# Reordering of the hand-over from the expert stage to the second MLP: tile 18 branch, flag computation and first-block normalisation waits

A Trainium2 kernel in raw Bass, reviewed for correctness before it was run.

## The reference

~~~python
import numpy as np
import jax
import jax.numpy as jnp
def _softmax(x, axis=-1):
    return jax.nn.softmax(x, axis=axis)
def _gelu(x):
    return jax.nn.gelu(x, approximate=True)
def _silu(x):
    return jax.nn.silu(x)
def _sigmoid(x):
    return jax.nn.sigmoid(x)
def _layernorm(x, axis=-1, eps=1e-05):
    m = jnp.mean(x, axis=axis, keepdims=True)
    v = jnp.var(x, axis=axis, keepdims=True)
    return (x - m) / jnp.sqrt(v + eps)
def _scatter_add(tgt, idx, src, axis=0):
    return tgt.at[idx].add(src)
def _segment_sum(src, seg, n):
    return jax.ops.segment_sum(src, seg, n)
kernel_name = 'mk_flamingo_gated_d1_seqx_r4_55e778'
def setup_inputs(seed: int=0):
    np.random.seed(seed)
    _w = jnp.asarray
    def _rec_inputs():
        import jax
        import jax.numpy as jnp
        _rk = jax.random.key(seed)
        x = -0.000125 + 0.9999 * jax.random.normal(jax.random.fold_in(_rk, 1), (4, 512, 512), jnp.float32)
        _lenS = 512 - jax.random.randint(jax.random.fold_in(_rk, 7), (4,), 0, max(1, 512 // 4) + 1, jnp.int32)
        _lenS2 = 512 - jax.random.randint(jax.random.fold_in(_rk, 8), (4,), 0, max(1, 512 // 4) + 1, jnp.int32)
        itok_BxS_13_99985 = jax.random.randint(jax.random.fold_in(_rk, 11), (4, 512), 13, 99986, jnp.int32)
        _ctx_2048P = jax.random.normal(jax.random.fold_in(_rk, 12), (4, 16, 512), jnp.float32)
        _ctx_2048c = jax.random.dirichlet(jax.random.fold_in(_rk, 512), 0.3 * jnp.ones((16,), jnp.float32), (4, 512))
        _ctx_2048t = jnp.einsum('bsk,bkd->bsd', _ctx_2048c, _ctx_2048P)
        _ctx_2048t = _ctx_2048t * jax.lax.rsqrt(jnp.mean(jnp.square(_ctx_2048t)) + 1e-12) * 0.953939
        ctx_2048 = 6.82029e-06 + 0.0200006 * (_ctx_2048t + 0.3 * jax.random.normal(jax.random.fold_in(_rk, 612), (4, 512, 512), jnp.float32))
        _g = jax.random.normal(jax.random.fold_in(_rk, 9001), (2, 1), jnp.float32)
        _g = jnp.sign(_g) * jnp.maximum(jnp.abs(_g), 1.0) + (_g == 0) * 1.0
        g_xattn = _g[0]
        g_ffn = _g[1]
        return (x, itok_BxS_13_99985, ctx_2048, g_xattn, g_ffn)
    x, itok_BxS_13_99985, ctx_2048, g_xattn, g_ffn = _rec_inputs()
    def _L0_xattn_setup():
        import jax, jax.numpy as jnp
        import numpy as np
        B, S, D = (4, 1024, 512)
        E = 4
        F = 2048 // E
        VOCAB = 25000
        key = jax.random.key(seed)
        k1, k2, k3, k4, k5 = jax.random.split(key, 5)
        hidden_states = jax.random.normal(k1, (B, S, D), dtype=jnp.float32)
        token_ids = jax.random.randint(k2, (B, S), 0, VOCAB, dtype=jnp.int64)
        Wg = jax.random.normal(k3, (E, F, D), dtype=jnp.float32) * 0.02
        Wu = jax.random.normal(k4, (E, F, D), dtype=jnp.float32) * 0.02
        Wd = jax.random.normal(k5, (E, D, F), dtype=jnp.float32) * 0.02
        return {'hidden_states': hidden_states, 'token_ids': token_ids, 'Wg': Wg, 'Wu': Wu, 'Wd': Wd}
    _L0_xattn_all = _L0_xattn_setup()
    _L0_xattn_in = {k: v for k, v in _L0_xattn_all.items() if k in ()}
    del _L0_xattn_all
    def _L0_ffn_setup():
        import jax, jax.numpy as jnp
        import numpy as np
        HIDDEN = 512
        INTER = 1408
        B, S = (2, 512)
        def _ternary(key, shape):
            return jax.random.randint(key, shape, -1, 2).astype(jnp.float32)
        key = jax.random.key(seed)
        ks = jax.random.split(key, 7)
        x = jax.random.normal(ks[0], (B, S, HIDDEN), dtype=jnp.float32)
        gate_w = _ternary(ks[1], (INTER, HIDDEN))
        up_w = _ternary(ks[2], (INTER, HIDDEN))
        down_w = _ternary(ks[3], (HIDDEN, INTER))
        gate_s = jax.random.uniform(ks[4], (INTER,), minval=0.01, maxval=0.1, dtype=jnp.float32)
        up_s = jax.random.uniform(ks[5], (INTER,), minval=0.01, maxval=0.1, dtype=jnp.float32)
        down_s = jax.random.uniform(ks[6], (HIDDEN,), minval=0.01, maxval=0.1, dtype=jnp.float32)
        return {'x': x, 'gate_w': gate_w, 'up_w': up_w, 'down_w': down_w, 'gate_s': gate_s, 'up_s': up_s, 'down_s': down_s}
    _L0_ffn_all = _L0_ffn_setup()
    _L0_ffn_in = {k: v for k, v in _L0_ffn_all.items() if k in ('gate_w', 'up_w', 'down_w', 'gate_s', 'up_s', 'down_s')}
    del _L0_ffn_all
    return {'x': x, 'itok_BxS_13_99985': itok_BxS_13_99985, 'ctx_2048': ctx_2048, 'g_xattn': g_xattn, 'g_ffn': g_ffn, 'L0_ffn_gate_w': _L0_ffn_in['gate_w'], 'L0_ffn_up_w': _L0_ffn_in['up_w'], 'L0_ffn_down_w': _L0_ffn_in['down_w'], 'L0_ffn_gate_s': _L0_ffn_in['gate_s'], 'L0_ffn_up_s': _L0_ffn_in['up_s'], 'L0_ffn_down_s': _L0_ffn_in['down_s']}
def reference(x, itok_BxS_13_99985, ctx_2048, g_xattn, g_ffn, L0_ffn_gate_w, L0_ffn_up_w, L0_ffn_down_w, L0_ffn_gate_s, L0_ffn_up_s, L0_ffn_down_s):
    import jax
    import jax.numpy as jnp
    def _L0_xattn_ref(hidden_states, token_ids, Wg, Wu, Wd):
        import jax, jax.numpy as jnp
        import numpy as np
        B, S, D = (4, 1024, 512)
        E = 4
        F = 2048 // E
        VOCAB = 25000
        tokens_per_expert = VOCAB // E
        tid = jnp.clip(token_ids, 0, VOCAB - 1)
        expert_ids = jnp.minimum(tid // tokens_per_expert, E - 1)
        out = jnp.zeros_like(hidden_states)
        for e in range(E):
            g = jax.nn.silu(jnp.einsum('bsd,fd->bsf', hidden_states, Wg[e]))
            u = jnp.einsum('bsd,fd->bsf', hidden_states, Wu[e])
            y = jnp.einsum('bsf,df->bsd', g * u, Wd[e])
            out = jnp.where((expert_ids == e)[..., None], y, out)
        return out
    def _L0_ffn_ref(x, gate_w, up_w, down_w, gate_s, up_s, down_s):
        import jax, jax.numpy as jnp
        import numpy as np
        HIDDEN = 512
        INTER = 1408
        B, S = (2, 512)
        def _ternary(key, shape):
            return jax.random.randint(key, shape, -1, 2).astype(jnp.float32)
        b, s, h = x.shape
        xf = x.reshape(b * s, h)
        g = jnp.einsum('th,ih->ti', xf, gate_w) * gate_s
        u = jnp.einsum('th,ih->ti', xf, up_w) * up_s
        hdn = jax.nn.silu(g) * u
        out = jnp.einsum('ti,hi->th', hdn, down_w) * down_s
        return out.reshape(b, s, -1)
    x = x + jnp.tanh(g_xattn[0]) * _L0_xattn_ref(_layernorm(x, axis=-1), itok_BxS_13_99985, ctx_2048, ctx_2048, ctx_2048)
    x = x + jnp.tanh(g_ffn[0]) * _L0_ffn_ref(_layernorm(x, axis=-1), L0_ffn_gate_w, L0_ffn_up_w, L0_ffn_down_w, L0_ffn_gate_s, L0_ffn_up_s, L0_ffn_down_s)
    return x
_drawn_inputs = setup_inputs
def setup_inputs(seed=0):
    import zlib
    import numpy as np
    out = dict(_drawn_inputs(seed))
    spreads = {}
    factors = {}
    for name, (base, spread) in spreads.items():
        noise = np.random.default_rng([zlib.crc32(name.encode()), seed]).standard_normal(out[name].shape)
        drawn = base * np.exp(spread * noise) if base else spread * noise
        out[name] = jnp.asarray(drawn.astype(out[name].dtype))
    for name, factor in factors.items():
        out[name] = (out[name] * factor).astype(out[name].dtype)
    return out
~~~

## The kernel before

This version passed the check below.

Parts that the change does not touch are left out, as marked.

~~~python
from contextlib import ExitStack
import concourse.bass as bass
from concourse import mybir
from concourse.bass import ds
F32 = mybir.dt.float32
F32R = mybir.dt.float32r
FP16 = mybir.dt.float16
I32 = mybir.dt.int32
U32 = mybir.dt.uint32
ALU = mybir.AluOpType
ACT = mybir.ActivationFunctionType
AX = mybir.AxisListType.X
P = 128
TOKENS = 2048
D = 512
KC = D // P
EXPERTS = 4
VOCAB = 25000
PER_EXPERT = VOCAB // EXPERTS
TILES = TOKENS // P
STEPS = TILES + EXPERTS - 1
CT = TOKENS // P
INTER = 1408
IC = INTER // P
BLOCK = 4
BLOCKS = TILES // BLOCK
PIECE = INTER // 2
PIECES = 2 * KC * 2
RING = 6
ROWS = 8
RAWS = 4
EPS = 1e-5
LO_BITS = (1 << 12) - 1
PASSES = [(0, 0), (1, 0), (0, 1)]
CTX_WORDS = EXPERTS * KC * 2 * D
XBUF_WORDS = BLOCK * 2 * D
PREP_AT = {5: 0, 6: 1, 7: 2, 8: 3}
# ... lines 38 to 41 left out
def build(nc, x, ids, ctxT, g_x, g_f, guT, dwT, gate_s, up_s, down_s, out):
    scratch = nc.dram_tensor("x1_rows", [2 * TOKENS + STEPS * P, D], F32).ap()
# ... lines 44 to 47 left out
    with ExitStack() as ctx:
        def sb(name, shape, dt):
            return ctx.enter_context(nc.sbuf_tensor(name, shape, dt))
        def psum(name):
            return ctx.enter_context(nc.psum_tensor(name, [P, D], F32))
        def sem(name):
            return ctx.enter_context(nc.semaphore(name))
# ... lines 55 to 79 left out
        oidx = sb("oidx", [P, TILES], U32)
        tiles = sb("tiles", [1, 2, STEPS], I32)
        inow = sb("inow", [P, 2], U32)
        hp = [nc.alloc_sbuf_tensor_at(f"hp{n}", [P, 2, D], F32R, offset=at) for n, at in enumerate(
# ... lines 84 to 93 left out
        def rt(name, shape, dt):
# ... lines 95 to 97 left out
            at = route_at[0]
            route_at[0] = (at + count * (2 if dt == FP16 else 4) + 31) // 32 * 32
            assert route_at[0] <= wgu_base + wgu_bytes - ctx_in_bytes
            return nc.alloc_sbuf_tensor_at(name, shape, dt, offset=at)
# ... lines 102 to 133 left out
        table = rt("table", [P, 3, STEPS], F32)
        empty = rt("empty", [P, 2, STEPS], F32)
        owner = rt("owner", [1, 4, STEPS], F32)
        bank = [psum(f"bank{n}") for n in range(8)]
        z_ps, y_ps, g_ps, u_ps = bank[0], bank[1], bank[0], bank[1]
        acc_ps = bank[2:6]
        xt_ps, ht_ps = bank[6], bank[7]
        def hslot(c):
            return hp[2 if c == IC - 1 else c % 2]
        def xbuf(b):
            base = CTX_WORDS - XBUF_WORDS * (b % 2)
            return work[:, ds(base, XBUF_WORDS)]
        def xpart(b, u, s):
            base = CTX_WORDS - XBUF_WORDS * (b % 2)
            return work[:, ds(base + (2 * u + s) * D, D)]
        def hpart(s):
            return work[:, CTX_WORDS + (2 + s) * D:CTX_WORDS + (3 + s) * D]
        def ctx_w(e, c, s):
# ... lines 152 to 154 left out
        names = """ids_in small_in consts route_pe route_sb route_step tables_ready
            piece_landed piece_hi piece_lo down_hi down_lo x_landed stored rows_a rows_b
            bn_parts bn_mv var_ready rstd_ready xn_ready xt_done xhi_ready xlo_ready
            z_done y_done silu_ready h_ready ht_done hhi_ready hlo_ready u_done d_done rows_ready
            scaled gates_ready dsb_ready ctx_hi ctx_lo out_stored index_now held
            check_landed bits_done sums_done loose_step loose_ready loose_counted flag_ready
            acc_done oidx_ready table_loaded""".split()
        S = {n: sem(n) for n in names}
# ... lines 163 to 165 left out
        def hold(eng):
            eng.sem_inc(S["held"])
        block = ctx.enter_context(nc.Block())
        @block.sync
        def _(sp):
# ... lines 171 to 194 left out
            def next_piece(q):
# ... lines 196 to 200 left out
                piece(*at)
            with sp.Fori(RAWS, RAWS + IC - 2) as q:
                next_piece(q)
                c, c_before, c_checked = sp.snap(q - 2), sp.snap(16 * (q - 2)), sp.snap(q - 2)
# ... lines 205 to 208 left out
                check_row(c)
            with sp.Fori(RAWS + IC - 2, PIECES) as q:
                next_piece(q)
            def load_rows(b):
# ... lines 213 to 234 left out
        def _(pool):
            pool.memset(half[:, :], -0.5).then_inc(S["consts"], 1)
            pool.memset(ident[:, :], 0.0).then_inc(S["consts"], 1)
            pool.memset(ones16[:, :], 1.0).then_inc(S["consts"], 1)
# ... lines 239 to 241 left out
            pool.affine_select(out=tri[:, :], in_=ones16[:, :], compare_op=ALU.is_gt, fill=0.0,
                               base=0, pattern=[[1, P]], channel_multiplier=-1).then_inc(S["consts"], 1)
            exact = dict(allow_small_or_imprecise_dtypes=True)
            pool.iota(iota_p[:, :], pattern=[[1, P]], base=0, channel_multiplier=0, **exact)\
                .then_inc(S["consts"], 1)
# ... lines 247 to 253 left out
            def gather(at, index):
                pool.indirect_dma_start(
                    rows[:, at, :], None, x, bass.IndirectOffsetOnAxis(ap=index, axis=0))\
                    .then_inc(S["x_landed"], 16)
            def store(at, index):
                pool.indirect_dma_start(
                    scratch, bass.IndirectOffsetOnAxis(ap=index, axis=0), rows[:, at, :], None)\
                    .then_inc(S["stored"], 16)
            def inverse_std(m):
                pool.wait_ge(S["var_ready"], m + 1)
                pool.tensor_tensor(rstd[:, 0:1], ve[:, 0:1], half[:, :], ALU.pow)\
                    .then_inc(S["rstd_ready"], 1)
            def first_inverse_std(t):
                pool.wait_ge(S["var_ready"], STEPS + t + 2)
                pool.tensor_tensor(rstd[:, 1 + t:3 + t], ve[:, 1 + t:3 + t],
                                   half[:, :].to_broadcast([P, 2]), ALU.pow).then_inc(S["rstd_ready"], 2)
            pool.wait_ge(S["tables_ready"], 1)
            for k in range(5):
# ... lines 272 to 274 left out
                if k >= 1:
                    inverse_std(k - 1) if k <= 2 else None
            inverse_std(2)
            inverse_std(3)
            pool.wait_ge(S["x_landed"], 16 * 5)
            gather(ring_slot(5), gidx[:, 5:6])
            pool.wait_ge(S["rows_ready"], 1)
            store(ring_slot(0), sidx[:, 0:1])
            with pool.Fori(0, 2) as i:
                for j in range(RING):
                    k = 2 + RING * i + j
# ... lines 286 to 292 left out
                    gather(ring_slot(2 + j + 4), inow[:, 0:1])
                    pool.wait_ge(S["rows_ready"], k)
                    hold(pool)
                    store(ring_slot(2 + j - 1), inow[:, 1:2])
            for k in range(14, STEPS + 1):
# ... lines 298 to 305 left out
                pool.wait_ge(S["stored"], 16 * (k - 1))
                pool.wait_ge(S["rows_ready"], k)
                store(ring_slot(k - 1), sidx[:, k - 1:k])
            pool.wait_ge(S["oidx_ready"], 1)
            for b in range(BLOCKS):
# ... lines 311 to 313 left out
                for u in range(BLOCK):
                    n, t = BLOCK * b + u, (u + 2) % BLOCK
                    pool.wait_ge(S["rows_ready"], STEPS + n + 1)
                    if b + 1 < BLOCKS:
                        if n:
                            pool.wait_ge(S["out_stored"], 16 * n)
                        done = S["out_stored"]
                    else:
                        done = last_stored[t]
                    pool.indirect_dma_start(
                        out, bass.IndirectOffsetOnAxis(ap=oidx[:, BLOCK * b + t:BLOCK * b + t + 1], axis=0),
                        rows[:, row_slot(b, t), :], None).then_inc(done, 16)
        @block.scalar
        def _(act):
            act.wait_ge(S["consts"], 1)
            act.activation(gg[:, 0:1], half[:, :], ACT.Silu).then_inc(S["table_loaded"], 1)
            for e in range(EXPERTS):
                act.wait_ge(ctx_landed[e], 16)
# ... lines 332 to 335 left out
            def x_hi(m, b, u, turned=xt_ps):
                act.wait_ge(S["xt_done"], m + 1)
                act.activation(xpart(b, u, 0), turned[:, :], ACT.Copy).then_inc(S["xhi_ready"], 1)
            def h_hi(k):
                act.wait_ge(S["ht_done"], k + 1)
                act.activation(hpart(0), ht_ps[:, :], ACT.Copy).then_inc(S["hhi_ready"], 1)
            def silu(k):
                act.wait_ge(S["z_done"], k + 1)
                act.activation(sh[:, :], z_ps[:, :], ACT.Silu).then_inc(S["silu_ready"], 1)
            def piece_hi(q):
                act.wait_ge(S["piece_landed"], 16 * (q + 1))
# ... lines 347 to 354 left out
            x_hi(1, 0, 0)
            with act.Fori(1, PIECES + 1) as k:
                h_hi(k - 1)
                piece_hi(k - 1)
# ... lines 359 to 364 left out
            h_hi(17)
            x_hi(19, 0, 2, bank[2])
            x_hi(20, 0, 3, bank[3])
            silu(18)
            h_hi(18)
            x_hi(21, 0, 0, bank[4])
            act.wait_ge(S["y_done"], STEPS)
            x_hi(22, 0, 1, bank[5])
            def down_hi(c):
                act.wait_ge(down_landed[c % 4], 16 * (c // 4 + 1))
                act.activation(down_w(c, 0), rows[:, 2 + c % 4, :], ACT.Copy).then_inc(S["down_hi"], 1)
            def chunk(b, c):
                n = STEPS + IC * b + c
                act.wait_ge(S["z_done"], n + 1)
                act.wait_ge(S["hlo_ready"], n)
                act.activation(sh[:, :], g_ps[:, :], ACT.Silu, scale=gs[:, 0, c:c + 1])\
                   .then_inc(S["silu_ready"], 1)
                act.wait_ge(S["h_ready"], n + 1)
                act.activation(hslot(c)[:, 0, :], sh[:, :], ACT.Copy).then_inc(S["hhi_ready"], 1)
            def mlp_block(b, first=False, last=False):
                for c in range(IC):
                    chunk(b, c)
                    if first:
                        for d in range(3 * c, min(3 * c + 3, IC)):
                            down_hi(d)
                    if c - 1 in PREP_AT and not last:
                        t = PREP_AT[c - 1]
                        x_hi(STEPS + BLOCK * (b + 1) + t, b + 1, (t + 2) % BLOCK)
            mlp_block(0, first=True)
            with act.Fori(1, BLOCKS - 1) as b:
                mlp_block(b)
            mlp_block(BLOCKS - 1, last=True)
        @block.vector
        def _(dve):
# ... lines 399 to 408 left out
            for e in range(1, EXPERTS):
                ins = dve.tensor_scalar(at_least[:, e, :], ids_f[:, :], float(PER_EXPERT * e), None,
                                        ALU.is_ge)
            then(ins)
# ... lines 413 to 418 left out
            dve.wait_ge(S["route_pe"], 1)
            then(dve.tensor_copy(before[:, :, :].rearrange("p a e -> p (a e)"), bank[2][:, 0:2 * EXPERTS]))
            then(dve.tensor_scalar(pad_i[:, :], before[:, 1, :], float(P - 1), None, ALU.add))
            then(dve.tensor_scalar(pad_i[:, :], pad_i[:, :], -P, None, ALU.bitwise_and))
            then(dve.tensor_copy(pad[:, :], pad_i[:, :]))
            dve.tensor_tensor_scan(pad_end[:, :], ones_f[:, 0:EXPERTS], pad[:, :], 0.0, ALU.mult, ALU.add)
# ... lines 425 to 443 left out
            then(dve.tensor_copy(place_i[:, 1, :], rank[:, :]))
            dve.tensor_scalar(low_i[:, :, :], place_i[:, :, :], P - 1, None, ALU.bitwise_and)
            then(dve.tensor_scalar(high_i[:, :, :], place_i[:, :, :], 7, None, ALU.logical_shift_right))
            dve.tensor_copy(low[:, :, :], low_i[:, :, :])
            then(dve.tensor_copy(high[:, :, :], high_i[:, :, :]))
# ... lines 449 to 457 left out
            dve.tensor_tensor(is_high[:, :, 2, :], is_high[:, :, 0, :], per(rank[:, :], STEPS), ALU.mult)\
               .then_inc(S["route_sb"], 1)
            dve.tensor_scalar(owner[:, 0, :], tile_at[:, :], pad_end[0:1, 0:1], None, ALU.is_ge)
            then(dve.tensor_scalar(owner[:, 1, :], tile_at[:, :], pad_end[0:1, 1:2], None, ALU.is_ge))
            then(dve.tensor_tensor(owner[:, 0, :], owner[:, 0, :], owner[:, 1, :], ALU.add))
            then(dve.scalar_tensor_tensor(out=owner[:, 2, :], in0=tile_at[:, :],
                                          scalar=pad_end[0:1, 2:3], in1=owner[:, 0, :],
                                          op0=ALU.is_ge, op1=ALU.add))
            then(dve.tensor_scalar(owner[:, 3, :], tile_at[:, :], pad_end[0:1, 3:4], None, ALU.is_ge))
            dve.tensor_copy(tiles[:, :, :], owner[:, 2:4, :])
            dve.wait_ge(S["route_pe"], 2)
            then(dve.tensor_copy(table[:, :, :].rearrange("p a k -> p (a k)"), bank[3][:, 0:3 * STEPS]))
            dve.tensor_copy(gidx[:, :], table[:, 1, :])
            then(dve.tensor_scalar(empty[:, 0, :], table[:, 0, :], -1.0, 1.0, ALU.mult, ALU.add))
            then(dve.tensor_tensor(empty[:, 1, :], empty[:, 0, :], dump[:, :], ALU.mult))
            dve.tensor_tensor(sidx[:, :], empty[:, 1, :], table[:, 2, :], ALU.add)\
               .then_inc(S["tables_ready"], 1)
            dve.memset(low_bits, 0).then_inc(S["bits_done"], 1)
            def ctx_lo(n):
                dve.wait_ge(S["ctx_hi"], n + 1)
                dve.tensor_tensor(ctx_w(n // KC, n % KC, 1), ctx_in[:, n // KC, n % KC, :],
                                  ctx_w(n // KC, n % KC, 0).bitcast(F32), ALU.subtract)\
                   .then_inc(S["ctx_lo"], 1)
            def stats(m, at):
                dve.bn_stats(bn[:, 0, :], rows[:, ds(at, 1), :]).then_inc(S["bn_parts"], 1)
                dve.wait_ge(S["bn_parts"], m + 1)
                hold(dve)
                dve.bn_aggr(mv[:, 0, :], bn[:, 0, :]).then_inc(S["bn_mv"], 1)
                dve.wait_ge(S["bn_mv"], m + 1)
                dve.tensor_scalar(ve[:, 0:1], mv[:, 0, 1:2], EPS, None, ALU.add)\
                   .then_inc(S["var_ready"], 1)
            def norm(m, at):
                dve.wait_ge(S["rstd_ready"], m + 1)
                dve.wait_ge(S["xt_done"], m) if not isinstance(m, int) or m else None
                dve.tensor_scalar(xn[:, :], rows[:, ds(at, 1), :], mv[:, 0, 0:1], rstd[:, 0:1],
                                  ALU.subtract, ALU.mult).then_inc(S["xn_ready"], 1)
            def first_stats(t):
                m = STEPS + t
                for i in range(2):
                    dve.bn_stats(bn[:, i, :], rows[:, row_slot(0, t + i), :]).then_inc(S["bn_parts"], 1)
                for i in range(2):
                    dve.wait_ge(S["bn_parts"], m + i + 1)
                    dve.bn_aggr(mv[:, 1 + t + i, :], bn[:, i, :]).then_inc(S["bn_mv"], 1)
                dve.wait_ge(S["bn_mv"], m + 2)
                dve.tensor_scalar(ve[:, 1 + t:3 + t], mv[:, 1 + t:3 + t, 1], EPS, None, ALU.add)\
                   .then_inc(S["var_ready"], 2)
            def first_norm(t):
                m = STEPS + t
                dve.wait_ge(S["rstd_ready"], m + 1)
                dve.wait_ge(S["xt_done"], m if t == 1 else m - 1)
                dve.tensor_scalar((tmp, xn)[t % 2][:, :], rows[:, row_slot(0, t), :],
                                  mv[:, 1 + t, 0:1], rstd[:, 1 + t:2 + t],
                                  ALU.subtract, ALU.mult).then_inc(S["xn_ready"], 1)
            def x_lo(m, b, u, turned=xt_ps):
                dve.wait_ge(S["xhi_ready"], m + 1)
                dve.tensor_tensor(xpart(b, u, 1), turned[:, :], xpart(b, u, 0).bitcast(F32), ALU.subtract)\
                   .then_inc(S["xlo_ready"], 1)
            def landed(k):
                dve.wait_ge(S["x_landed"], 16 * (k + 1))
            def hidden(k):
                dve.wait_ge(S["silu_ready"], k + 1)
                dve.tensor_tensor(sh[:, :], z_ps[:, :], sh[:, :], ALU.mult).then_inc(S["h_ready"], 1)
            def h_lo(k):
                dve.wait_ge(S["hhi_ready"], k + 1)
                dve.tensor_tensor(hpart(1), ht_ps[:, :], hpart(0).bitcast(F32), ALU.subtract)\
                   .then_inc(S["hlo_ready"], 1)
            def update(k):
                at = ring_slot(k)
                dve.wait_ge(S["y_done"], k + 1)
                dve.scalar_tensor_tensor(out=rows[:, ds(at, 1), :], in0=y_ps[:, :].unsqueeze(1),
                                         scalar=tg[:, 0:1], in1=rows[:, ds(at, 1), :],
                                         op0=ALU.mult, op1=ALU.add).then_inc(S["rows_ready"], 1)
            def piece_lo(q):
                dve.wait_ge(S["piece_hi"], q + 1)
                at = ds(q % 2 * PIECE, PIECE)
                dve.tensor_tensor(wgu[:, ds(q // 2, 1), 1, at], raw[:, ds(q % RAWS, 1), :],
                                  wgu[:, ds(q // 2, 1), 0, at].bitcast(F32), ALU.subtract)\
                   .then_inc(S["piece_lo"], 1)
            def check(c):
                dve.wait_ge(S["check_landed"], 16 * (c + 1))
                dve.wait_ge(S["bits_done"], c + 1)
                dve.scalar_tensor_tensor(out=low_bits.unsqueeze(1), in0=checked[:, ds(c % 2, 1), :],
                                         scalar=LO_BITS, in1=low_bits.unsqueeze(1),
                                         op0=ALU.bitwise_and, op1=ALU.bitwise_or)\
                   .then_inc(S["bits_done"], 1)
            def step(k):
                h_lo(k - 1)
                norm(k + 1, ring_slot(k + 1))
                landed(k + 2)
                stats(k + 2, ring_slot(k + 2))
                piece_lo(k - 1)
                hidden(k)
                x_lo(k + 1, 0, 0)
                update(k - 1)
            for n in range(5):
# ... lines 553 to 557 left out
            for n in range(6, 9):
                ctx_lo(n)
            x_lo(0, 0, 0)
            for n in range(9, EXPERTS * KC):
                ctx_lo(n)
# ... lines 563 to 572 left out
            hidden(0)
            x_lo(1, 0, 0)
            dve.wait_ge(S["gates_ready"], 1)
            dve.tensor_scalar(dsb[:, :], dsb[:, :], tg[:, 1:2], None, ALU.mult).then_inc(S["dsb_ready"], 1)
            dve.wait_ge(S["route_pe"], 3)
            dve.tensor_copy(oidx[:, :], bank[4][:, 0:TILES]).then_inc(S["oidx_ready"], 1)
            with dve.Fori(1, IC + 1) as k:
                step(k)
                check(k - 1)
            dve.wait_ge(S["bits_done"], IC + 1)
            dve.tensor_reduce(loose[:, 1:2], low_bits, AX, ALU.max).then_inc(S["loose_step"], 1)
            with dve.Fori(IC + 1, PIECES + 1) as k:
                step(k)
            h_lo(16)
            norm(18, ring_slot(18))
            dve.wait_ge(S["rows_a"], 16)
            first_stats(0)
            hidden(17)
            x_lo(18, 0, 0)
            dve.wait_ge(S["loose_step"], 1)
            first_norm(0)
            first_norm(1)
            dve.wait_ge(S["sums_done"], PIECES)
            dve.tensor_reduce(loose[:, 0:1], lo_sums[:, :], AX, ALU.add).then_inc(S["loose_step"], 1)
            update(16)
            dve.wait_ge(S["loose_step"], 2)
            dve.tensor_tensor(loose[:, 2:3], loose[:, 0:1], loose[:, 1:2], ALU.add)\
               .then_inc(S["loose_step"], 1)
            h_lo(17)
            dve.wait_ge(S["loose_step"], 3)
            dve.tensor_scalar(loose[:, 3:4], loose[:, 2:3], 0.0, None, ALU.not_equal)\
               .then_inc(S["loose_ready"], 1)
            x_lo(19, 0, 2, bank[2])
            dve.wait_ge(S["rows_b"], 16)
            first_stats(2)
            x_lo(20, 0, 3, bank[3])
            hidden(18)
            first_norm(2)
            first_norm(3)
            dve.wait_ge(S["loose_counted"], 1)
            dve.tensor_scalar(flag[:, :], bank[5][0:1, 0:1], 0.0, None, ALU.is_lt)\
               .then_inc(S["flag_ready"], 1)
            update(17)
            h_lo(18)
            x_lo(21, 0, 0, bank[4])
            update(18)
            x_lo(22, 0, 1, bank[5])
            def down_lo(c):
                dve.wait_ge(S["down_hi"], c + 1)
                dve.tensor_tensor(down_w(c, 1), rows[:, 2 + c % 4, :], down_w(c, 0).bitcast(F32),
                                  ALU.subtract).then_inc(S["down_lo"], 1)
            def chunk(b, c):
                n = STEPS + IC * b + c
                dve.wait_ge(S["silu_ready"], n + 1)
                dve.wait_ge(S["u_done"], n - STEPS + 1)
                dve.scalar_tensor_tensor(out=sh[:, :], in0=u_ps[:, :], scalar=gs[:, 1, c:c + 1],
                                         in1=sh[:, :], op0=ALU.mult, op1=ALU.mult)\
                   .then_inc(S["h_ready"], 1)
                dve.wait_ge(S["hhi_ready"], n + 1)
                dve.tensor_tensor(hslot(c)[:, 1, :], sh[:, :],
                                  hslot(c)[:, 0, :].bitcast(F32), ALU.subtract)\
                   .then_inc(S["hlo_ready"], 1)
            def prepare(b, t):
                m = STEPS + BLOCK * b + t
                at = row_slot(b, t)
                if t == 0:
                    dve.wait_ge(S["rows_a"], 16 * (b + 1))
                if t == 2:
                    dve.wait_ge(S["rows_b"], 16 * (b + 1))
                stats(m, at)
                norm(m, at)
            def scale(b, u):
                n = BLOCK * b + u
                buf = (tmp, xn)[u % 2]
                dve.wait_ge(S["acc_done"], n + 1)
                if u >= 2:
                    dve.wait_ge(S["rows_ready"], STEPS + n - 1)
                dve.tensor_tensor(buf[:, :].unsqueeze(1), acc_ps[u][:, :].unsqueeze(1),
                                  dsb[:, :].unsqueeze(1), ALU.mult).then_inc(S["scaled"], 1)
            def add(b, u):
                at = row_slot(b, (u + 2) % BLOCK)
                dve.wait_ge(S["scaled"], BLOCK * (b + 1) + u + 1)
                dve.tensor_tensor(rows[:, ds(at, 1), :], rows[:, ds(at, 1), :],
                                  (tmp, xn)[u % 2][:, :].unsqueeze(1), ALU.add)\
                   .then_inc(S["rows_ready"], 1)
            def finish(b):
                dve.wait_ge(S["rows_ready"], STEPS + BLOCK * b)
                for u in range(0, BLOCK, 2):
                    scale(b, u)
                    scale(b, u + 1)
                    add(b, u)
                    add(b, u + 1)
            def mlp_block(b, first=False, last=False):
                for c in range(IC):
                    chunk(b, c)
                    if first:
                        for d in range(3 * c, min(3 * c + 3, IC)):
                            down_lo(d)
                    if c == 0 and not first:
                        dve.wait_ge(S["xt_done"], STEPS + BLOCK * (b + 1))
                        finish(b - 1)
                    if c - 1 in PREP_AT and not last:
                        t = PREP_AT[c - 1]
                        x_lo(STEPS + BLOCK * (b + 1) + t, b + 1, (t + 2) % BLOCK)
                    if c in PREP_AT and not last:
                        if PREP_AT[c] == 0:
                            dve.wait_ge(S["rows_ready"], STEPS + BLOCK * b)
                        prepare(b + 1, PREP_AT[c])
            dve.sem_inc(S["scaled"], BLOCK)
            mlp_block(0, first=True)
            with dve.Fori(1, BLOCKS - 1) as b:
                mlp_block(b)
            mlp_block(BLOCKS - 1, last=True)
            finish(BLOCKS - 1)
        @block.tensor
        def _(pe):
            pe.wait_ge(S["consts"], 9)
            pe.wait_ge(S["route_sb"], 1)
            pe.matmul(bank[2][:, 0:EXPERTS], tri[:, :], here16[:, :], start=True, stop=True)
            pe.matmul(bank[2][:, EXPERTS:2 * EXPERTS], ones16[:, :], here16[:, :], start=True, stop=True)\
              .then_inc(S["route_pe"], 1)
            pe.wait_ge(S["route_sb"], 2)
            for c in range(CT):
                mm = pe.matmul(bank[3][:, 0:3 * STEPS], is_low[0][:, c, :],
                               is_high[:, c, :, :].rearrange("p a k -> p (a k)"),
                               start=c == 0, stop=c == CT - 1)
            mm.then_inc(S["route_pe"], 1)
            def first_turn_x(t):
                pe.wait_ge(S["xn_ready"], STEPS + t + 1)
                for c in range(KC):
                    mm = pe.transpose(bank[2 + t][:, c * P:(c + 1) * P],
                                      (tmp, xn)[t % 2][:, c * P:(c + 1) * P], ident[:, :])
                mm.then_inc(S["xt_done"], 1)
            def turn_x(m):
                pe.wait_ge(S["xn_ready"], m + 1)
                if not isinstance(m, int) or m:
                    pe.wait_ge(S["xlo_ready"], m)
                for c in range(KC):
                    mm = pe.transpose(xt_ps[:, c * P:(c + 1) * P], xn[:, c * P:(c + 1) * P], ident[:, :])
                mm.then_inc(S["xt_done"], 1)
            def expert_product(out_ps, part, e):
                last = len(PASSES) * KC - 1
                for n in range(last + 1):
                    (s, w), c = PASSES[n // KC], n % KC
                    mm = pe.matmul(out_ps[:, :], part(s)[:, c * P:(c + 1) * P], ctx_w(e, c, w),
                                   start=n == 0, stop=n == last)
                return mm
            def expert(k):
                return pe.value_load(tiles[0:1, 0, ds(k, 1)], min_val=0, max_val=EXPERTS - 1)
            def first_product(k):
                expert_product(z_ps, lambda s: xpart(0, 0, s), expert(k)).then_inc(S["z_done"], 1)
            def turn_h(k):
                pe.wait_ge(S["h_ready"], k + 1)
                for c in range(KC):
                    mm = pe.transpose(ht_ps[:, c * P:(c + 1) * P], sh[:, c * P:(c + 1) * P], ident[:, :])
                mm.then_inc(S["ht_done"], 1)
            def second_product(k):
                expert_product(y_ps, hpart, expert(k)).then_inc(S["y_done"], 1)
            def before_first(k):
                pe.wait_ge(S["xlo_ready"], k + 1)
            def before_second(k):
                pe.wait_ge(S["hlo_ready"], k + 1)
                if not isinstance(k, int) or k:
                    pe.wait_ge(S["rows_ready"], k)
            def unless_empty(k, product, done):
                empty = pe.value_load(tiles[0:1, 1, k:k + 1], min_val=0, max_val=1)
                with pe.If(empty < 1):
                    product(k)
                with pe.Else():
                    pe.sem_inc(S[done], 1)
            turn_x(0)
            pe.wait_ge(S["tables_ready"], 1)
            pe.wait_ge(S["ctx_lo"], EXPERTS * KC)
            before_first(0)
            first_product(0)
            turn_x(1)
            pe.wait_ge(S["route_sb"], 3)
            for c in range(CT):
                mm = pe.matmul(bank[4][:, 0:TILES], is_low[1][:, c, :], is_high2[:, c, :],
                               start=c == 0, stop=c == CT - 1)
            mm.then_inc(S["route_pe"], 1)
            turn_h(0)
            with pe.Fori(1, PIECES + 1) as k:
                before_first(k)
                first_product(k)
                turn_x(k + 1)
                before_second(k - 1)
                second_product(k - 1)
                turn_h(k)
            before_first(17)
            first_product(17)
            turn_x(18)
            before_second(16)
            second_product(16)
            turn_h(17)
            first_turn_x(0)
            first_turn_x(1)
            before_first(18)
            unless_empty(18, first_product, "z_done")
            pe.wait_ge(S["loose_ready"], 1)
            pe.matmul(bank[5][0:1, 0:1], loose[:, 3:4], half[:, :], start=True, stop=True)\
              .then_inc(S["loose_counted"], 1)
            before_second(17)
            second_product(17)
            turn_h(18)
            first_turn_x(2)
            pe.wait_ge(S["flag_ready"], 1)
            first_turn_x(3)
            before_second(18)
            unless_empty(18, second_product, "y_done")
            def inner_product(out_ps, b, row, c, passes):
                last = len(passes) * KC - 1
                for n in range(last + 1):
                    (w, s), h = passes[n // KC], n % KC
                    moving = xbuf(b).rearrange("p (u s h j) -> p s h u j", u=BLOCK, s=2, h=KC)[:, s, h]
                    mm = pe.matmul(out_ps[:, :], wgu[:, row + h, w, c * P:(c + 1) * P], moving,
                                   start=n == 0, stop=n == last)
                return mm
            def down_product(b, c, passes):
                pe.wait_ge(S["hlo_ready"], STEPS + IC * b + c + 1)
                pe.wait_ge(S["down_lo"], c + 1)
                for u in range(BLOCK):
                    if c == 0:
                        pe.wait_ge(S["scaled"], BLOCK * b + u + 1)
                    for n, (w, s) in enumerate(passes):
                        mm = pe.matmul(acc_ps[u][:, :], hslot(c)[:, s, u * P:(u + 1) * P],
                                       down_w(c, w), start=c == 0 and n == 0,
                                       stop=c == IC - 1 and n == len(passes) - 1)
                    if c == IC - 1:
                        mm.then_inc(S["acc_done"], 1)
            def second_mlp(passes):
                with pe.Fori(0, BLOCKS) as b:
                    pe.wait_ge(S["xlo_ready"], STEPS + BLOCK * (b + 1))
                    for c in range(IC):
                        n = STEPS + IC * b + c
                        pe.wait_ge(S["silu_ready"], n)
                        inner_product(g_ps, b, 0, c, passes).then_inc(S["z_done"], 1)
                        pe.wait_ge(S["h_ready"], n)
                        inner_product(u_ps, b, KC, c, passes).then_inc(S["u_done"], 1)
                        if c - 1 in PREP_AT:
                            with pe.If(b < BLOCKS - 1):
                                turn_x(STEPS + BLOCK * (b + 1) + PREP_AT[c - 1])
                        if c:
                            down_product(b, c - 1, passes)
                        else:
                            with pe.If(b > 0):
                                down_product(b - 1, IC - 1, passes)
                down_product(BLOCKS - 1, IC - 1, passes)
            pe.wait_ge(S["rows_ready"], STEPS)
            has_lo = pe.value_load(flag[0:1, 0:1], min_val=0, max_val=1)
            with pe.If(has_lo > 0):
                second_mlp([(0, 0), (1, 0), (0, 1)])
            with pe.Else():
                second_mlp([(0, 0), (0, 1)])
def kernel(x, itok_BxS_13_99985, ctx_2048, g_xattn, g_ffn, L0_ffn_gate_w, L0_ffn_up_w,
           L0_ffn_down_w, L0_ffn_gate_s, L0_ffn_up_s, L0_ffn_down_s):
    import numpy as np
    import concourse.bacc as bacc
    from concourse.bass_utils import run_bass_kernel_spmd
    x, ids, ctx, gate, up, down = (np.asarray(a) for a in (
        x, itok_BxS_13_99985, ctx_2048, L0_ffn_gate_w, L0_ffn_up_w, L0_ffn_down_w))
    arrays = {
        "x": np.ascontiguousarray(x.reshape(TOKENS, D)),
        "ids": np.ascontiguousarray(ids.reshape(P, CT)),
        "ctxT": np.ascontiguousarray(ctx.transpose(0, 2, 1)),
        "g_x": np.asarray(g_xattn),
        "g_f": np.asarray(g_ffn),
        "guT": np.ascontiguousarray(np.concatenate([gate.T, up.T])),
        "dwT": np.ascontiguousarray(down.T),
        "gate_s": np.ascontiguousarray(np.asarray(L0_ffn_gate_s).reshape(IC, P).T),
        "up_s": np.ascontiguousarray(np.asarray(L0_ffn_up_s).reshape(IC, P).T),
        "down_s": np.asarray(L0_ffn_down_s),
    }
    nc = bacc.Bacc("TRN2", target_bir_lowering=False, num_devices=1)
    args = [nc.dram_tensor(n, a.shape, mybir.dt.from_np(a.dtype), kind="ExternalInput").ap()
            for n, a in arrays.items()]
    out = nc.dram_tensor("out", (TOKENS, D), F32, kind="ExternalOutput").ap()
    build(nc, *args, out)
    r = run_bass_kernel_spmd(nc, [arrays], core_ids=[0])
    return r.results[0]["out"].reshape(4, TOKENS // 4, D)
~~~

## The change

The change shortens the stretch between the last expert tiles and the second MLP. The test for an empty tile 18 moves into one branch that holds the whole PE tail, so an empty tile skips both of its products and tile 17's second product announces both completions. The low-part flag is counted in `z_ps` instead of bank 5, which lets the four first-block transposes run without waiting for the flag. `first_norm` now waits only for the transposes that last read its buffer, and the MLP's first gate product may start before the last row update has finished.

~~~diff
--- before.py
+++ after.py
@@ -503,9 +503,10 @@
                    .then_inc(S["var_ready"], 2)
             def first_norm(t):
                 m = STEPS + t
                 dve.wait_ge(S["rstd_ready"], m + 1)
-                dve.wait_ge(S["xt_done"], m if t == 1 else m - 1)
+                if t:
+                    dve.wait_ge(S["xt_done"], m - 1)
                 dve.tensor_scalar((tmp, xn)[t % 2][:, :], rows[:, row_slot(0, t), :],
                                   mv[:, 1 + t, 0:1], rstd[:, 1 + t:2 + t],
                                   ALU.subtract, ALU.mult).then_inc(S["xn_ready"], 1)
             def x_lo(m, b, u, turned=xt_ps):
@@ -608,16 +609,16 @@
             x_lo(20, 0, 3, bank[3])
             hidden(18)
             first_norm(2)
             first_norm(3)
+            x_lo(21, 0, 0, bank[4])
+            h_lo(18)
             dve.wait_ge(S["loose_counted"], 1)
-            dve.tensor_scalar(flag[:, :], bank[5][0:1, 0:1], 0.0, None, ALU.is_lt)\
+            dve.tensor_scalar(flag[:, :], z_ps[0:1, 0:1], 0.0, None, ALU.is_lt)\
                .then_inc(S["flag_ready"], 1)
             update(17)
-            h_lo(18)
-            x_lo(21, 0, 0, bank[4])
+            x_lo(22, 0, 1, bank[5])
             update(18)
-            x_lo(22, 0, 1, bank[5])
             def down_lo(c):
                 dve.wait_ge(S["down_hi"], c + 1)
                 dve.tensor_tensor(down_w(c, 1), rows[:, 2 + c % 4, :], down_w(c, 0).bitcast(F32),
                                   ALU.subtract).then_inc(S["down_lo"], 1)
@@ -725,22 +726,16 @@
                 pe.wait_ge(S["h_ready"], k + 1)
                 for c in range(KC):
                     mm = pe.transpose(ht_ps[:, c * P:(c + 1) * P], sh[:, c * P:(c + 1) * P], ident[:, :])
                 mm.then_inc(S["ht_done"], 1)
-            def second_product(k):
-                expert_product(y_ps, hpart, expert(k)).then_inc(S["y_done"], 1)
+            def second_product(k, tiles_done=1):
+                expert_product(y_ps, hpart, expert(k)).then_inc(S["y_done"], tiles_done)
             def before_first(k):
                 pe.wait_ge(S["xlo_ready"], k + 1)
             def before_second(k):
                 pe.wait_ge(S["hlo_ready"], k + 1)
                 if not isinstance(k, int) or k:
                     pe.wait_ge(S["rows_ready"], k)
-            def unless_empty(k, product, done):
-                empty = pe.value_load(tiles[0:1, 1, k:k + 1], min_val=0, max_val=1)
-                with pe.If(empty < 1):
-                    product(k)
-                with pe.Else():
-                    pe.sem_inc(S[done], 1)
             turn_x(0)
             pe.wait_ge(S["tables_ready"], 1)
             pe.wait_ge(S["ctx_lo"], EXPERTS * KC)
             before_first(0)
@@ -767,20 +762,29 @@
             turn_h(17)
             first_turn_x(0)
             first_turn_x(1)
             before_first(18)
-            unless_empty(18, first_product, "z_done")
-            pe.wait_ge(S["loose_ready"], 1)
-            pe.matmul(bank[5][0:1, 0:1], loose[:, 3:4], half[:, :], start=True, stop=True)\
-              .then_inc(S["loose_counted"], 1)
-            before_second(17)
-            second_product(17)
-            turn_h(18)
-            first_turn_x(2)
-            pe.wait_ge(S["flag_ready"], 1)
-            first_turn_x(3)
-            before_second(18)
-            unless_empty(18, second_product, "y_done")
+            def last_tiles(empty):
+                if empty:
+                    pe.sem_inc(S["z_done"], 1)
+                else:
+                    first_product(18)
+                before_second(17)
+                second_product(17, 2 if empty else 1)
+                turn_h(18)
+                pe.wait_ge(S["loose_ready"], 1)
+                pe.matmul(z_ps[0:1, 0:1], loose[:, 3:4], half[:, :], start=True, stop=True)\
+                  .then_inc(S["loose_counted"], 1)
+                first_turn_x(2)
+                first_turn_x(3)
+                if not empty:
+                    before_second(18)
+                    second_product(18)
+            no_18 = pe.value_load(tiles[0:1, 1, STEPS - 1:STEPS], min_val=0, max_val=1)
+            with pe.If(no_18 > 0):
+                last_tiles(empty=True)
+            with pe.Else():
+                last_tiles(empty=False)
             def inner_product(out_ps, b, row, c, passes):
                 last = len(passes) * KC - 1
                 for n in range(last + 1):
                     (w, s), h = passes[n // KC], n % KC
@@ -806,8 +810,10 @@
                     for c in range(IC):
                         n = STEPS + IC * b + c
                         pe.wait_ge(S["silu_ready"], n)
                         inner_product(g_ps, b, 0, c, passes).then_inc(S["z_done"], 1)
+                        if c == 0:
+                            pe.wait_ge(S["rows_ready"], STEPS)
                         pe.wait_ge(S["h_ready"], n)
                         inner_product(u_ps, b, KC, c, passes).then_inc(S["u_done"], 1)
                         if c - 1 in PREP_AT:
                             with pe.If(b < BLOCKS - 1):
@@ -817,9 +823,9 @@
                         else:
                             with pe.If(b > 0):
                                 down_product(b - 1, IC - 1, passes)
                 down_product(BLOCKS - 1, IC - 1, passes)
-            pe.wait_ge(S["rows_ready"], STEPS)
+            pe.wait_ge(S["flag_ready"], 1)
             has_lo = pe.value_load(flag[0:1, 0:1], min_val=0, max_val=1)
             with pe.If(has_lo > 0):
                 second_mlp([(0, 0), (1, 0), (0, 1)])
             with pe.Else():
~~~

## The check

The check is the build for the chip, then a run in the instruction-level simulator with its race detector on. The run must end, and the outputs must be finite and agree with the reference within bounds. The ways it can end:

A. it passes
B. a data race: two accesses to the same memory (SBUF, PSUM or DRAM) that nothing orders, a PSUM bank conflict among them
C. a semaphore race: a wait that different increments can meet, or an increment or clear that is not ordered with a wait and can change what the wait sees
D. deadlock or hang: instructions wait on each other for ever, whether the build finds the cycle, the simulator stops, or the run times out
E. NaN or inf turns up in an output or on the way
F. wrong values: finite, but they differ from the reference by more than the check allows
G. a read of memory that was never written or still holds another tile's data, or an access out of bounds
H. the build refuses the kernel: no space, an operand or instruction that the hardware rules do not allow, or a check of the builder such as low-precision accumulation
I. the chip stops the program with an error

## The review, before the run

**`first_norm` buffers.** `turn_x(18)` brings `xt_done` to 19, and `first_turn_x(0..3)` bring it to 20 through 23.
- t=1 overwrites `xn` and waits for 19, which is `turn_x(18)`.
- t=2 overwrites `tmp` and waits for 20. t=3 overwrites `xn` and waits for 21. Both are exact.
- t=0 drops its wait. No PE read of `tmp` precedes it in the code shown. Safe.

**`z_ps` as the flag's bank.** The count matmul follows `turn_h(18)`, which waits for `h_ready` 19. By then `silu(18)` and `hidden(18)` have read the bank. DVE reads it after `loose_counted`, and the next writer, `inner_product(g_ps, ...)`, follows `pe.wait_ge(S["flag_ready"], 1)`. Safe.

**`y_ps` / `u_ps`.** `update(18)` is the last reader. The new wait for `rows_ready` at `STEPS` stands before the first product into `u_ps`. Safe.

**Bank 5.** The flag no longer uses it, so `first_turn_x(3)` needs no flag wait. Safe.

**Counts.** `z_done` reaches 19 in both branches. `y_done` reaches 19 as 17+2 or as 17+1+1. `loose_counted`, `ht_done` and `xt_done` advance equally in both.

**Deadlock.** DVE now runs `x_lo(22, ...)` before `update(18)`.
- It needs `x_hi(22)`, which needs `y_done` 19.
- With tile 18 present, that needs `hlo_ready` 19 and `rows_ready` 18. Both come from `h_lo(18)` and `update(17)`, which are earlier on DVE. No cycle.

**`hpart` against `xpart(0, 1, ·)`.** These are the same bytes. `hpart(0)` starts at `CTX_WORDS + 2*D`, and `xpart(0,1,0)` starts at `CTX_WORDS + (2*1+0)*D`. ACT's `x_hi(22, 0, 1, bank[5])` therefore overwrites the `hpart(0)` that DVE's `h_lo(18)` reads. The guard is `act.wait_ge(S["y_done"], STEPS)`.

Before the change, `before_second(18)` stood outside the branch. Even for an empty tile, PE waited for `hlo_ready` 19 before raising `y_done` to 19, so the guard covered `h_lo(18)`.

In the new empty branch, `second_product(17, 2 if empty else 1)` raises `y_done` to 19 after waiting only for `hlo_ready` 18. The other waits ahead of `x_hi(22)` are:
- `xt_done` 23, from `first_turn_x(3)`, which needs `xn_ready` 23 from `first_norm(3)`. DVE issues `first_norm(3)` before `h_lo(18)`.
- `h_ready` 19 and `loose_ready` 1, passed on through PE. Both come from DVE work ahead of `h_lo(18)`.

Nothing ACT has waited for lies after `h_lo(18)`. In the other direction, `h_lo(18)` waits only for `hhi_ready` 19, and the preceding `x_lo(21)` waits for `xhi_ready` 22. Neither implies that `x_hi(22)` has or has not run.

The new DVE order makes the bad interleaving likely. When `x_hi(21)` ends, ACT can go straight to `x_hi(22)`, while DVE must first run `x_lo(21)` and then `h_lo(18)`. Engines are ordered only by semaphores (the Trainium skill, "Trainium Architecture — The Big Picture"), so this is an unordered read and write of 512 words on every partition.

The result is harmless: tile 18's low half is never multiplied, and `x_lo(22)` later overwrites `hpart(1)`. Outputs would still match, but a race detector judges the accesses. In the non-empty branch `before_second(18)` still orders them.

**Is the empty branch taken?** Ids below 18750 split over experts 0–2 at about 128 tokens each. The rest, about 1664 = 13×128, go to expert 3. All 19 tiles are used only if three of the four counts exceed their multiple of 128, roughly one draw in five. The existence of the special case also suggests that tile 18 is empty for the checked inputs.

**Numerics.** The products and passes are unchanged. An empty tile's `update(18)` uses stale finite `y_ps`, as before.

**Least trusted place:** the early `y_done` increment by 2 in `last_tiles(empty=True)`, with `h_lo(18)` against `x_hi(22)`.

Chances: A 16%, B 75%, C 2%, D 2%, E 1%, F 2%, G 1%, H 1%, I 0%.

Forecast: B.

## The result

The version failed with a data race.

~~~text
RaceCondition: Single-core race (core 0)
WRITE(work) without proper synchronization with prior op WRITE(work) which is Activation instruction #109, but this WRITE is only synchronized with Activation instructions through #108.
Prior Instruction I-759 : ACT Activation wait:S[ht_done]>=19 out=[dt.float32r@work_set+17408:[[20480, 128], [1, 512]]] in=[dt.float32@bank7_set:[[512, 128], [1, 512]], 0, 1, 0] func=ActivationFunctionType.Copy  update:S[hhi_ready]++1
Current Instruction I-764 : ACT Activation wait:S[xt_done]>=23 out=[dt.float32r@work_set+17408:[[20480, 128], [1, 512]]] in=[dt.float32@bank5_set:[[512, 128], [1, 512]], 0, 1, 0] func=ActivationFunctionType.Copy  update:S[xhi_ready]++1
~~~

## The repair

A later version passed the same check. Against the failing version:

~~~diff
--- before.py
+++ after.py
@@ -362,18 +362,19 @@
             h_hi(16)
             silu(17)
             x_hi(18, 0, 0)
             h_hi(17)
             x_hi(19, 0, 2, bank[2])
             x_hi(20, 0, 3, bank[3])
             silu(18)
             h_hi(18)
             x_hi(21, 0, 0, bank[4])
+            act.wait_ge(S["hlo_ready"], STEPS)
             act.wait_ge(S["y_done"], STEPS)
             x_hi(22, 0, 1, bank[5])
             def down_hi(c):
                 act.wait_ge(down_landed[c % 4], 16 * (c // 4 + 1))
                 act.activation(down_w(c, 0), rows[:, 2 + c % 4, :], ACT.Copy).then_inc(S["down_hi"], 1)
             def chunk(b, c):
                 n = STEPS + IC * b + c
                 act.wait_ge(S["z_done"], n + 1)
                 act.wait_ge(S["hlo_ready"], n)
~~~

## Why

**The shared bytes.** `hpart(0)` and `xpart(0, 1, 0)` are the same words of `work`. `CTX_WORDS` is 4·4·2·512 = 16384. `hpart(0)` starts at `CTX_WORDS + 2*D` = 17408. `xpart(0, 1, 0)` starts at `CTX_WORDS + (2*1 + 0)*D` = 17408. Both instructions in the message write `work_set+17408`.

**The two instructions.** The prior one waits for `ht_done` 19 and reads bank 7, which is `h_hi(18)`. The current one waits for `xt_done` 23 and reads bank 5, which is `x_hi(22, 0, 1, bank[5])`. Both run on ACT, so the missing order is between two writes of one engine. The detector does not accept program order there; it wants a completion that a semaphore carries back to ACT.

**Where the order used to come from.** ACT's guard is `act.wait_ge(S["y_done"], STEPS)`, that is 19. Before the change, `before_second(18)` stood outside the emptiness test, so in both cases PE waited for `hlo_ready` 19 before raising `y_done` to 19. The 19th `hlo_ready` comes from `h_lo(18)`, which waits for `hhi_ready` 19, the completion of `h_hi(18)`. The chain therefore closed: `h_hi(18)`, `h_lo(18)`, PE, `y_done`, ACT.

**What the change removed.** In the empty branch, `second_product(17, 2 if empty else 1)` raises `y_done` from 17 to 19 at once. PE has then waited only for `hlo_ready` 18, and `before_second(18)` sits under `if not empty:`.

The remaining wait, `xt_done` 23, follows `turn_h(18)`. PE waited there for `h_ready` 19, which `hidden(18)` raises after `silu_ready` 19. So ACT knows that `silu(18)` is done and nothing later. `silu(18)` stands directly before `h_hi(18)` on ACT, which fits "only synchronized with Activation instructions through #108" when #109 is `h_hi(18)`.

It also follows that the failing run took the empty branch. The other branch still waits for `hlo_ready` 19 before `y_done` reaches 19.

**Other pairs with the same gap.** By the same reading, two more pairs had lost their order in this branch:
- DVE's read of `hpart(0)` in `h_lo(18)` against ACT's write in `x_hi(22)`.
- DVE's two writes of `hpart(1)`, in `h_lo(18)` and in `x_lo(22, 0, 1, bank[5])`.

The tool reported neither. Whether it would have reported them later is not settled.

**The repair.** Its one added line is `act.wait_ge(S["hlo_ready"], STEPS)` ahead of `x_hi(22)`.
- The 19th increment can only be that of `h_lo(18)`, because DVE reaches the `hlo_ready` increments of `chunk` after it.
- Through `hhi_ready` 19 the wait covers the write of `h_hi(18)`. Directly, it covers the read by `h_lo(18)`. Through `xhi_ready` 23 it also places `x_lo(22)` after `h_lo(18)`.
- It adds no cycle: `h_lo(18)` and the `x_lo(21)` before it need `h_hi(18)` and `x_hi(21)`, and both stand earlier on ACT than the new wait.

This restores the missing edge rather than hiding it from the checker. The `y_done` wait stays, and it still keeps `x_hi(22)` behind PE's reads of `hpart`.

**What the repair leaves alone.** The flag in `z_ps`, the shorter `first_norm` waits, the moved `rows_ready` wait and the double `y_done` increment are all in the version that passed, so none of them fails the check once the added wait is there. No run shown establishes that the non-empty branch was executed.

## On a chip

Probably no wrong output: the Trainium skill's "PSUM — Partial Sum Buffer" calls ScalarE's queue strict FIFO, and `x_hi(21)` stands between the two writes, though no chip measurement of such a pair is shown. By the code, the unordered read in `h_lo(18)` could form a wrong low half. In the empty branch no product multiplies it, and `x_lo(22)` writes over it later on DVE.

## The review in hindsight

The review forecast B and named the cause. The deciding step was to compare addresses, "These are the same bytes", and then to follow `y_done` back through the new empty branch, where PE has waited "only for `hlo_ready` 18". It also explained why the old placement of `before_second(18)` had covered this, and it judged correctly that the empty branch was the likely one.

There is one real gap. It described the fault only as "an unordered read and write of 512 words on every partition", between DVE and ACT. The tool reported two ACT writes, `h_hi(18)` and `x_hi(22)`, to those words.

The review did not ask whether a semaphore ordered the two writes of ACT to those words. Asking which wait tells ACT that its own `h_hi(18)` has completed would have found the reported pair: before the change, the only such path ran through `h_lo(18)` and `hlo_ready` 19. The missing edge is the same one, so the forecast did not suffer.

## What to carry to other kernels

When a branch skips work and raises that work's completion semaphore early, list everyone who waits on the semaphore and everything its old value implied. It may have been the only proof that a third engine had finished with a shared buffer. Resolve aliased views to word offsets, and check pairs of writes on one engine too: the race detector here did not take program order as synchronisation. If the skipped stage still has live producers or readers, wait on their own semaphore directly, as the passing version does.
